# A change to a kernel

A Trainium2 kernel in raw Bass. Each change is traced through the code before it is run; then its result is given, and at the end why.

## The inputs

From the reference program:

~~~python
kernel_name = 'mk_adaln_ffn_d1_seqx_r4_e41378'
_drawn_inputs = setup_inputs
def setup_inputs(seed: int=0):
    np.random.seed(seed)
    _w = jnp.asarray
    def _rec_inputs():
        import jax
        import jax.numpy as jnp
        _rk = jax.random.key(seed)
        x = -7.109e-05 + 0.9999 * jax.random.normal(jax.random.fold_in(_rk, 1), (128, 64, 1024), jnp.float32)
        _lenS = 64 - jax.random.randint(jax.random.fold_in(_rk, 7), (128,), 0, max(1, 64 // 4) + 1, jnp.int32)
        _lenS2 = 64 - jax.random.randint(jax.random.fold_in(_rk, 8), (128,), 0, max(1, 64 // 4) + 1, jnp.int32)
        itok_B_0_15 = jax.random.randint(jax.random.fold_in(_rk, 11), (128,), 0, 16, jnp.int32)
        return (x, itok_B_0_15)
    x, itok_B_0_15 = _rec_inputs()
    def _L0_cond_setup():
        import jax, jax.numpy as jnp
        import numpy as np
        NUM_CONDITIONS = 16
        IN_CH = 64
        OUT_CH = 64
        B = 64
        T = 1024
        key = jax.random.key(seed)
        k_x, k_w, k_c = jax.random.split(key, 3)
        x = jax.random.normal(k_x, (B, IN_CH, T), dtype=jnp.float32)
        bound = float(np.sqrt(6.0 / IN_CH))
        weights = jax.random.uniform(k_w, (NUM_CONDITIONS, IN_CH, OUT_CH), dtype=jnp.float32, minval=-bound, maxval=bound)
        condition = jax.random.randint(k_c, (B,), 0, NUM_CONDITIONS, dtype=jnp.int64)
        return {'x': x, 'weights': weights, 'condition': condition}
    _L0_cond_all = _L0_cond_setup()
    _L0_cond_in = {k: v for k, v in _L0_cond_all.items() if k in ('weights',)}
    del _L0_cond_all
    def _L0_ffn_setup():
        import jax, jax.numpy as jnp
        import numpy as np
        FP8_MAX = 448.0
        EPS = 1e-12
        key = jax.random.key(seed)
        k1, k2 = jax.random.split(key)
        x = jax.random.normal(k1, (4, 512, 1024), dtype=jnp.float32)
        weight = jax.random.normal(k2, (1024, 1024), dtype=jnp.float32) * 0.02
        bias = jnp.zeros((1024,), dtype=jnp.float32)
        return {'x': x, 'weight': weight, 'bias': bias}
    _L0_ffn_all = _L0_ffn_setup()
    _L0_ffn_in = {k: v for k, v in _L0_ffn_all.items() if k in ('weight', 'bias')}
    del _L0_ffn_all
    return {'x': x, 'itok_B_0_15': itok_B_0_15, 'L0_cond_weights': _L0_cond_in['weights'], 'L0_ffn_weight': _L0_ffn_in['weight'], 'L0_ffn_bias': _L0_ffn_in['bias']}
def setup_inputs(seed=0):
    import zlib
    import numpy as np
    out = dict(_drawn_inputs(seed))
    spreads = {'L0_ffn_bias': (0.0, 0.1)}
    factors = {}
    for name, (base, spread) in spreads.items():
        noise = np.random.default_rng([zlib.crc32(name.encode()), seed]).standard_normal(out[name].shape)
        drawn = base * np.exp(spread * noise) if base else spread * noise
        out[name] = jnp.asarray(drawn.astype(out[name].dtype))
    for name, factor in factors.items():
        out[name] = (out[name] * factor).astype(out[name].dtype)
    return out
~~~

## The kernel

This version passes the check below. Lines that stand in the diff are not repeated here, as marked.

~~~python
import concourse.bass as bass
from concourse import mybir
from contextlib import ExitStack
F32 = mybir.dt.float32
F16 = mybir.dt.float16
I16 = mybir.dt.int16
I32 = mybir.dt.int32
ALU = mybir.AluOpType
ACT = mybir.ActivationFunctionType
AX_X = mybir.AxisListType.X
P = 128
BANK = 512
# ... lines 13 to 19 stand in the diff
    O, _ = ffn_w.shape
    PAIRS = B * C // P
    TC = T // P
# ... lines 23 to 35 stand in the diff
        def sem(name):
            return ctx.enter_context(nc.semaphore(name))
        x_ring = sb("x_ring", [P, RING, T], F32)
        y_keep = sb("y_keep", [P, KEEP * T], F32)
# ... lines 40 to 73 stand in the diff
        s_chain = sem("dve_chain")
        s_pmax = sem("partition_max_ready")
        s_pmaxt = sem("partition_max_transposed")
        s_row = sem("scale_row_ready")
        s_rowb = sem("scale_row_bcast")
        s_scal = sem("scales_ready")
# ... lines 80 to 299 stand in the diff
            def link(ins):
                done[0] += 1
                ins.then_inc(s_chain, 1)
# ... lines 303 to 309 stand in the diff
                if col:
                    link(last)
# ... lines 312 to 356 stand in the diff
            with dve.Fori(0, TURNS - 1) as turn:
                for r in range(RING):
# ... lines 359 to 369 stand in the diff
    from concourse.bass_utils import run_bass_kernel_spmd
    inputs = {"x": x, "cond": itok_B_0_15, "cond_w": L0_cond_weights, "ffn_w": L0_ffn_weight, "ffn_b": L0_ffn_bias}
    nc = bacc.Bacc("TRN2", target_bir_lowering=False, num_devices=1)
    arrays, args = {}, []
    for name, a in inputs.items():
        a = np.ascontiguousarray(a)
        arrays[f"in_{name}"] = a
        args.append(nc.dram_tensor(f"in_{name}", a.shape, mybir.dt.from_np(a.dtype), kind="ExternalInput").ap())
    out = nc.dram_tensor("out", arrays["in_x"].shape, F32, kind="ExternalOutput").ap()
    adaln_ffn_kernel(nc, *args, out)
    result = run_bass_kernel_spmd(nc, [arrays], core_ids=[0])
    return result.results[0]["out"]
~~~

## The check

Each version is built for the chip and then run in the instruction-level simulator with its race detector on. The run must end, and the outputs must be finite and agree with the reference within bounds. A version can fail by a data race, a semaphore race, a deadlock, NaN or inf, wrong values, a read of memory that it has not written, or a refusal by the build. The simulator fills memory that was never written with NaN and refuses most reads of bytes that still belong to an earlier tile.

## Change 1, to the kernel above

~~~diff
--- before.py
+++ after.py
@@ -13,7 +13,8 @@
 Q_MAX = 448.0
 EPS = 1e-12
 RING = 8
-KEEP = 32
+SELS = 4
+KEEP = 36
 def adaln_ffn_kernel(nc: bass.Bass, x, cond, cond_w, ffn_w, ffn_b, out):
     B, C, T = x.shape
     NCOND, _, D = cond_w.shape
@@ -23,13 +24,20 @@
     OC = O // P
     LATE = PAIRS - KEEP
     HALVES = O // BANK
-    assert 2 * C == P and D == C and T == TC * P and O == HALVES * BANK
-    KTURNS, LTURNS, TURNS = KEEP // RING, LATE // RING, PAIRS // RING
-    assert KEEP % RING == 0 and LATE % RING == 0 and LTURNS > 1 and KTURNS >= 4
-    assert 2 * TC * D == 2 * BANK and T == 2 * BANK and OC == RING and OC % LTURNS == 0
+    TURNS = PAIRS // RING
+    MIXED = LATE // (RING // 2)
+    GROUPS = PAIRS // SELS
+    assert 2 * C == P and D == C and T == 2 * BANK and O == HALVES * BANK and OC == RING
+    SCALE_AT = 8
+    assert LATE % SELS == 0 and RING == 2 * SELS and MIXED == TURNS - 1 and KEEP - 2 * RING >= SCALE_AT + 3 * SELS
     x_rows = x.rearrange("b c t -> (b c) t")
     out_rows = out.rearrange("b c t -> (b c) t")
-    cond_w_rows = cond_w.rearrange("k c d -> c k d")
+    def is_late(turn, r):
+        return turn != MIXED and r % 2 == 1
+    def pair_at(turn, r):
+        if isinstance(turn, int) and turn == MIXED:
+            return PAIRS - RING + r
+        return turn * SELS + (r // 2 if r % 2 else LATE + r // 2)
     with ExitStack() as ctx:
         def sb(name, shape, dt):
             return ctx.enter_context(nc.sbuf_tensor(name, shape, dt))
@@ -40,34 +48,39 @@
         w_qt = sb("w_qt", [P, TC, O], F16)
         bias = sb("bias", [P, O], F32)
         w_all = sb("w_all", [P, NCOND, D], F32)
-        w_sel = sb("w_sel", [P, RING, P], F32)
-        q_int = sb("q_int", [P, 2, T], I16)
-        x_q = sb("x_q", [P, 2, T], F16)
-        ident = sb("ident", [P, P], F32)
-        ident16 = sb("ident16", [P, P], F16)
-        ones = sb("ones", [1, P], F32)
-        bias_row = sb("bias_row", [1, O], F32)
-        cond_raw = sb("cond_raw", [1, B], I32)
+        w_sel = sb("w_sel", [P, SELS, P], F32)
+        x_q = sb("x_q", [P, 2, T], I16)
         cond_in = sb("cond_in", [1, B], I32)
         w_max = sb("w_max", [P, OC], F32)
         y_max = sb("y_max", [P, PAIRS], F32)
         part_max = sb("part_max", [P, 2], F32)
         scal_row = sb("scal_row", [1, 8], F32)
         scal = sb("scal", [P, 4], F32)
-        w_at = (KEEP - 2 * RING) * T
+        consts = x_q[:, :, :].rearrange("p b t -> p (b t)").bitcast(F32)
+        ident = consts[:, 0:P]
+        ident16 = consts[:, P:P + P // 2].bitcast(F16)
+        ones = consts[0:1, 2 * P:3 * P]
+        bias_row = y_keep[0:1, 0:O]
+        cond_raw = y_keep[0:1, O:O + B].bitcast(I32)
+        RAW = KEEP - 2 * RING
+        w_at = RAW * T
         half = OC * T // 2
         w_raw = y_keep[:, w_at:w_at + 2 * half].rearrange("p (c t) -> p c t", c=OC)
         w_int = y_keep[:, w_at + 2 * half:w_at + 3 * half].bitcast(I16)
         w_q = y_keep[:, w_at + 3 * half:w_at + 4 * half].bitcast(F16)
         ps_y = ctx.enter_context(nc.psum_tensor("ps_y", [P, 2, T], F32))
-        ps_o = ctx.enter_context(nc.psum_tensor("ps_o", [P, 2, HALVES * BANK], F32))
-        s_small = sem("small_loaded")
+        ps_o = ctx.enter_context(nc.psum_tensor("ps_o", [P, 2, O], F32))
+        max_row = ps_y[0:1, 1, 0:P]
+        scal_all = ps_y[:, 1, BANK:BANK + 4]
+        s_biasrow = sem("bias_row_loaded")
+        s_cond = sem("cond_ready")
+        s_wcond = sem("cond_w_loaded")
         s_wload = sem("w_loaded")
         s_xload = [sem(f"x_loaded{r}") for r in range(RING)]
         s_stored = [sem(f"out_stored{r}") for r in range(RING)]
         s_zero = sem("consts_zeroed")
+        s_ones = sem("ones_ready")
         s_const = sem("consts_ready")
-        s_cond = sem("cond_ready")
         s_sel = sem("w_sel_ready")
         s_bcast = sem("bias_bcast")
         s_bias = sem("bias_ready")
@@ -80,220 +93,224 @@
         s_wint = sem("w_rounded")
         s_wclip = sem("w_clipped")
         s_wtr = sem("w_transposed")
-        s_wqt = sem("w_qt_ready")
+        s_round = sem("y_rounded")
+        s_biased = sem("x_plus_bias_ready")
+        s_xq = sem("x_q_ready")
         s_y = sem("y_done")
         s_yred = sem("y_reduced")
         s_ycopy = sem("y_copied")
-        s_round = sem("y_rounded")
-        s_biased = sem("x_plus_bias_ready")
-        s_xq = sem("x_q_ready")
+        s_wqt = sem("w_qt_ready")
         s_main = sem("product_done")
         s_fin = sem("out_ready")
         block = ctx.enter_context(nc.Block())
         @block.sync
         def _(sp):
-            sp.dma_start(cond_raw[:, :], cond.rearrange("(a b) -> a b", a=1)).then_inc(s_cond, 16)
+            sp.dma_start(bias_row, ffn_b.rearrange("(a o) -> a o", a=1)).then_inc(s_biasrow, 16)
+            sp.dma_start(cond_raw, cond.rearrange("(a b) -> a b", a=1)).then_inc(s_cond, 16)
             for h in range(2):
-                sp.dma_start(w_all[h * C:(h + 1) * C, :, :], cond_w_rows).then_inc(s_small, 16)
-            sp.dma_start(bias_row[:, :], ffn_b.rearrange("(a o) -> a o", a=1)).then_inc(s_small, 16)
+                sp.dma_start(w_all[h * C:(h + 1) * C, :, :], cond_w.rearrange("k c d -> c k d")).then_inc(s_wcond, 16)
             def load_x(turn, r):
                 sp.wait_ge(s_y, turn * RING + (r + 1))
                 sp.dma_start(x_ring[:, r, :], x_rows[bass.ds((turn * RING + r) * P, P), :]
                              ).then_inc(s_xload[r], 16)
-            per_turn = OC // LTURNS
-            with sp.Fori(0, LTURNS) as turn:
+            with sp.Fori(0, OC // 2) as turn:
                 for r in range(RING):
                     load_x(turn, r)
-                    if (r + 1) % (RING // per_turn) == 0:
-                        c = turn * per_turn + r // (RING // per_turn)
+                    if r % 4 == 3:
+                        c = turn * 2 + r // 4
                         sp.dma_start(y_keep[:, bass.ds(c * T + w_at, T)],
                                      ffn_w[bass.ds(c * P, P), :]).then_inc(s_wload, 16)
-            with sp.Fori(LTURNS, TURNS) as turn:
+            with sp.Fori(OC // 2, TURNS) as turn:
                 for r in range(RING):
                     load_x(turn, r)
             for r in range(RING):
-                pair = LATE + r
+                pair = pair_at(0, r)
                 sp.wait_ge(s_y, PAIRS + r + 1)
                 sp.dma_start(x_ring[:, r, :], x_rows[pair * P:(pair + 1) * P, :]).then_inc(s_xload[r], 16)
-            def store(step, slot, pair):
-                sp.wait_ge(s_fin, 2 + step + 1)
-                sp.dma_start(out_rows[bass.ds(pair * P, P), :], x_ring[:, slot, :]).then_inc(s_stored[slot], 16)
-            def load(slot, pair, stores):
-                sp.wait_ge(s_stored[slot], 16 * stores)
-                sp.dma_start(x_ring[:, slot, :], x_rows[bass.ds(pair * P, P), :]).then_inc(s_xload[slot], 16)
-            for j in range(2):
-                store(j, j, LATE + j)
-            with sp.Fori(0, KTURNS - 1) as turn:
-                for r in range(RING):
-                    j = turn * RING + (r + 2)
-                    store(j, (r + 2) % RING, LATE + j)
-                    load(r, LATE + turn * RING + (RING + r), turn + 1)
-            for r in range(RING):
-                j = (KTURNS - 1) * RING + r + 2
-                store(j, (r + 2) % RING, LATE + j if j < KEEP else j - KEEP)
-                load(r, r, KTURNS)
-            with sp.Fori(0, LTURNS - 1) as turn:
-                for r in range(RING):
-                    j = turn * RING + (r + 2)
-                    store(KEEP + j, (r + 2) % RING, j)
-                    load(r, turn * RING + (RING + r), KTURNS + 1 + turn)
-            for j in range(PAIRS - RING + 2, PAIRS):
-                store(j, j % RING, j - KEEP)
-            for r in range(RING):
-                sp.wait_ge(s_stored[r], 16 * (TURNS))
+            def store(turn, r):
+                sp.wait_ge(s_fin, turn * RING + (2 + r + 1))
+                sp.dma_start(out_rows[bass.ds(pair_at(turn, r) * P, P), :], x_ring[:, r, :]
+                             ).then_inc(s_stored[r], 16)
+            def store_and_load(turn, r):
+                store(turn - 1 if r < 6 else turn, (r + 2) % RING)
+                sp.wait_ge(s_stored[r], turn * 16)
+                sp.dma_start(x_ring[:, r, :], x_rows[bass.ds(pair_at(turn, r) * P, P), :]).then_inc(s_xload[r], 16)
+            store(0, 0)
+            store(0, 1)
+            with sp.Fori(1, MIXED) as turn:
+                for r in range(RING):
+                    store_and_load(turn, r)
+            for r in range(RING):
+                store_and_load(MIXED, r)
+            for r in range(2, RING - 1):
+                store(MIXED, r)
+            for n in range(HALVES):
+                half_out = slice(n * BANK, (n + 1) * BANK)
+                sp.wait_ge(s_fin, 2 + PAIRS + n)
+                sp.dma_start(out_rows[(PAIRS - 1) * P:, half_out], x_ring[:, RING - 1, half_out]
+                             ).then_inc(s_stored[RING - 1], 16)
+            for r in range(RING):
+                sp.wait_ge(s_stored[r], 16 * (TURNS + (r == RING - 1)))
         @block.gpsimd
         def _(pool):
-            pool.memset(ident[:, :], 0.0).then_inc(s_zero, 1)
-            pool.memset(ident16[:, :], 0.0).then_inc(s_zero, 1)
+            pool.memset(ones, 1.0).then_inc(s_ones, 1)
             pool.memset(w_sel[:, :, :], 0.0).then_inc(s_zero, 1)
-            pool.memset(ones[:, :], 1.0).then_inc(s_const, 1)
+            pool.memset(ident, 0.0).then_inc(s_zero, 1)
+            pool.memset(ident16, 0.0).then_inc(s_zero, 1)
             pool.wait_ge(s_zero, 3)
             for m in (ident, ident16):
-                pool.affine_select(out=m[:, :], in_=m[:, :], compare_op=ALU.not_equal, fill=1.0, base=0,
+                pool.affine_select(out=m, in_=m, compare_op=ALU.not_equal, fill=1.0, base=0,
                                    pattern=[[-1, P]], channel_multiplier=1).then_inc(s_const, 1)
-            pool.wait_ge(s_const, 3)
-            pool.wait_ge(s_small, 48)
-            pool.wait_ge(s_cond, 17)
-            def select(turn, first_pair):
-                for r in range(RING):
-                    if r % 2 == 0:
+            def select(group, first_pair):
+                for q in range(SELS):
+                    if q % 2 == 0:
                         _, idx = nc.values_load_multi_w_load_instructions(
-                            cond_in[0:1, bass.ds((first_pair + r) * 2, 4)], engines=[mybir.EngineType.Pool],
+                            cond_in[0:1, bass.ds((first_pair + q) * 2, 4)], engines=[mybir.EngineType.Pool],
                             min_val=0, max_val=NCOND - 1,
                             skip_runtime_bounds_check_because="cond_in is clamped to the table's range")
-                    pool.wait_ge(s_y, turn * RING + (r + 1))
+                    pool.wait_ge(s_y, group * SELS + (RING - SELS + q + 1))
                     for h in range(2):
-                        last = pool.tensor_copy(w_sel[h * C:(h + 1) * C, r, h * D:(h + 1) * D],
-                                                w_all[h * C:(h + 1) * C, bass.ds(idx[2 * (r % 2) + h], 1), :]
+                        last = pool.tensor_copy(w_sel[h * C:(h + 1) * C, q, h * D:(h + 1) * D],
+                                                w_all[h * C:(h + 1) * C, bass.ds(idx[2 * (q % 2) + h], 1), :]
                                                 .rearrange("p a d -> p (a d)"))
                     last.then_inc(s_sel, 1)
-            with pool.Fori(0, LTURNS + 2) as turn:
-                select(turn, turn * RING)
-            pool.wait_ge(s_scal, 1)
-            pool.wait_ge(s_sel, (LTURNS + 2) * RING)
-            for c in range(OC):
-                pool.tensor_scalar(w_int[:, c * T:(c + 1) * T], w_raw[:, c, :], scal[:, 0:1], 0.0,
-                                   ALU.mult, ALU.add).then_inc(s_wint, 1)
-            pool.wait_ge(s_wint, OC)
-            with pool.Fori(LTURNS + 2, LTURNS + 3) as turn:
-                select(turn, turn * RING)
-            pool.wait_ge(s_sel, (LTURNS + 3) * RING)
-            for c in range(OC):
-                pool.tensor_scalar(w_q[:, c * T:(c + 1) * T], w_int[:, c * T:(c + 1) * T], Q_MAX, -Q_MAX,
-                                   ALU.min, ALU.max).then_inc(s_wclip, 1)
-            pool.wait_ge(s_wclip, OC)
-            with pool.Fori(LTURNS + 3, TURNS) as turn:
-                select(turn, turn * RING)
-            with pool.Fori(TURNS, TURNS + LTURNS) as turn:
-                select(turn, (turn - TURNS) * RING)
-        def y_of_pair(pe, turn, r, buf):
-            pe.wait_ge(s_sel, turn * RING + (r + 1))
+            pool.wait_ge(s_const, 2)
+            pool.wait_ge(s_wcond, 32)
+            pool.wait_ge(s_cond, 17)
+            first = (LATE + SCALE_AT) // SELS
+            with pool.Fori(0, first) as group:
+                select(group, group * SELS)
+            for n in range(3):
+                select(first + n, (first + n) * SELS)
+                pool.wait_ge(s_scal, 1)
+                pool.wait_ge(s_sel, (first + n + 1) * SELS)
+                for c in range(3 * n, min(3 * n + 3, OC)):
+                    pool.tensor_scalar(w_int[:, c * T:(c + 1) * T], w_raw[:, c, :], scal[:, 0:1], 0.0,
+                                       ALU.mult, ALU.add).then_inc(s_wint, 1)
+                pool.wait_ge(s_wint, min(3 * n + 3, OC))
+            with pool.Fori(first + 3, GROUPS) as group:
+                select(group, group * SELS)
+            with pool.Fori(GROUPS, GROUPS + LATE // SELS) as group:
+                select(group, (group - GROUPS) * SELS)
+        def y_of_pair(pe, group, r, sel, buf):
+            pe.wait_ge(s_sel, group * SELS + (sel + 1))
             for c in range(TC):
                 last = pe.matmul(ps_y[:, buf, c * P:(c + 1) * P], x_ring[:, r, c * P:(c + 1) * P],
-                                 w_sel[:, r, :], start=True, stop=True)
+                                 w_sel[:, sel, :], start=True, stop=True)
             last.then_inc(s_y, 1)
         def cross_partition_max(pe, col):
             pe.wait_ge(s_pmax, col + 1)
-            pe.transpose(ps_o[0:1, 0, 0:P], part_max[:, col:col + 1], ident[:, :]).then_inc(s_pmaxt, 1)
+            pe.transpose(max_row, part_max[:, col:col + 1], ident).then_inc(s_pmaxt, 1)
             pe.wait_ge(s_row, col + 1)
-            pe.matmul(ps_o[:, 1, 0:4], ones[:, :], scal_row[:, 4:8], start=True, stop=True).then_inc(s_rowb, 1)
+            pe.matmul(scal_all, ones, scal_row[:, 4:8], start=True, stop=True).then_inc(s_rowb, 1)
         @block.tensor
         def _(pe):
             pe.sem_inc(s_y, RING)
             pe.sem_inc(s_main, 2)
-            pe.wait_ge(s_const, 3)
-            pe.wait_ge(s_small, 48)
+            pe.wait_ge(s_ones, 1)
+            pe.wait_ge(s_biasrow, 16)
             for n in range(HALVES):
-                last = pe.matmul(ps_y[:, 0, n * BANK:(n + 1) * BANK], ones[:, :], bias_row[:, n * BANK:(n + 1) * BANK],
+                last = pe.matmul(ps_o[:, 0, n * BANK:(n + 1) * BANK], ones, bias_row[:, n * BANK:(n + 1) * BANK],
                                  start=True, stop=True)
             last.then_inc(s_bcast, 1)
+            def first_y(turn, r):
+                pe.wait_ge(s_xload[r], (turn + 1) * 16)
+                pe.wait_ge(s_yred, turn * RING + (r + 1))
+                y_of_pair(pe, 2 * turn + r // SELS, r, r % SELS, r % 2)
+            def kept_y(turn, r):
+                pe.wait_ge(s_xload[r], (turn + 1) * 16)
+                pe.wait_ge(s_ycopy, turn * RING + r + 1 - LATE)
+                y_of_pair(pe, 2 * turn + r // SELS, r, r % SELS, r % 2)
+            with pe.Fori(0, LATE // RING) as turn:
+                for r in range(RING):
+                    first_y(turn, r)
+            for r in range(LATE % RING):
+                first_y(LATE // RING, r)
+            pe.wait_ge(s_yred, 2 + LATE)
+            for p in range(LATE, LATE + SCALE_AT):
+                kept_y(p // RING, p % RING)
+            pe.wait_ge(s_ycopy, 2 + SCALE_AT)
+            cross_partition_max(pe, 0)
+            pe.wait_ge(s_scal, 1)
+            for r in range((LATE + SCALE_AT) % RING, RING):
+                kept_y((LATE + SCALE_AT) // RING, r)
+            with pe.Fori((LATE + SCALE_AT) // RING + 1, TURNS - 1) as turn:
+                for r in range(RING):
+                    kept_y(turn, r)
             pe.wait_ge(s_bias, 1)
-            with pe.Fori(0, LTURNS) as turn:
-                for r in range(RING):
-                    pe.wait_ge(s_xload[r], (turn + 1) * 16)
-                    pe.wait_ge(s_yred, turn * RING + (r + 1))
-                    y_of_pair(pe, turn, r, r % 2)
-            def kept_y(turn, r):
-                pe.wait_ge(s_xload[r], (turn + (LTURNS + 1)) * 16)
-                pe.wait_ge(s_ycopy, turn * RING + (r + 1))
-                y_of_pair(pe, turn + LTURNS, r, r % 2)
-            pe.wait_ge(s_yred, 2 + LATE)
-            for r in range(RING):
-                kept_y(0, r)
-            cross_partition_max(pe, 0)
-            with pe.Fori(1, KTURNS - 1) as turn:
-                for r in range(RING):
-                    kept_y(turn, r)
-            pe.wait_ge(s_scal, 1)
-            pe.wait_ge(s_wclip, OC)
+            pe.wait_ge(s_wclip, 1)
             for r in range(RING):
                 pe.wait_ge(s_wqt, r + 1)
                 for c in range(TC):
                     last = pe.matmul(ps_o[:, r % 2, c * P:(c + 1) * P], w_q[:, r * T + c * P:r * T + (c + 1) * P],
-                                     ident16[:, :], start=True, stop=True)
+                                     ident16, start=True, stop=True)
                 last.then_inc(s_wtr, 1)
-                kept_y(KTURNS - 1, r)
-            pe.wait_ge(s_wqt, 2 + OC)
+                kept_y(TURNS - 1, r)
+            pe.wait_ge(s_ycopy, 2 + KEEP)
             cross_partition_max(pe, 1)
-            def product(step, buf):
-                pe.wait_ge(s_fin, step + 1)
-                pe.wait_ge(s_xq, step + 3)
+            def product_half(buf, n, c):
+                half_out = slice(n * BANK, (n + 1) * BANK)
+                return pe.matmul(ps_o[:, buf, half_out], x_q[:, buf, c * P:(c + 1) * P].bitcast(F16),
+                                 w_qt[:, c, half_out], start=(c == 0), stop=(c == TC - 1))
+            def product_waits(turn, r):
+                pe.wait_ge(s_fin, turn * RING + (r + 1))
+                pe.wait_ge(s_xq, turn * RING + (r + 1))
+            def product(turn, r):
+                product_waits(turn, r)
                 for c in range(TC):
                     for n in range(HALVES):
-                        last = pe.matmul(ps_o[:, buf, n * BANK:(n + 1) * BANK], x_q[:, buf, c * P:(c + 1) * P],
-                                         w_qt[:, c, n * BANK:(n + 1) * BANK], start=(c == 0), stop=(c == TC - 1))
+                        last = product_half(r % 2, n, c)
                 last.then_inc(s_main, 1)
-            def late_y(turn, r):
-                pe.wait_ge(s_xload[r], (turn + (PAIRS + KEEP) // RING + 1) * 16)
-                pe.wait_ge(s_round, turn * RING + (KEEP + r - 1))
-                y_of_pair(pe, turn + TURNS, r, r % 2)
-            pe.wait_ge(s_ycopy, 2 + KEEP)
-            pe.wait_ge(s_scal, 2)
-            with pe.Fori(0, KTURNS - 1) as turn:
-                for r in range(RING):
-                    product(turn * RING + r, r % 2)
-            for r in range(RING):
-                if r == RING - 1:
-                    late_y(0, 0)
-                product(KEEP - RING + r, r % 2)
-            with pe.Fori(0, LTURNS - 1) as turn:
-                for r in range(RING):
-                    late_y(turn + (r + 1) // RING, (r + 1) % RING)
-                    product(turn * RING + (KEEP + r), r % 2)
-            for r in range(RING):
-                if r < RING - 1:
-                    late_y(LTURNS - 1, r + 1)
-                product(PAIRS - RING + r, r % 2)
+            pe.wait_ge(s_wqt, 2 + OC)
+            with pe.Fori(0, MIXED) as turn:
+                for r in range(RING):
+                    if is_late(0, r + 1):
+                        sel = r // 2
+                        pe.wait_ge(s_xload[r + 1], (turn + (TURNS + 1)) * 16)
+                        pe.wait_ge(s_round, turn * RING + (max(r - 2, 0)))
+                        y_of_pair(pe, turn + GROUPS, r + 1, sel, sel % 2)
+                    product(turn, r)
+            for r in range(RING - 1):
+                product(MIXED, r)
+            product_waits(MIXED, RING - 1)
+            for n in range(HALVES):
+                for c in range(TC):
+                    last = product_half((RING - 1) % 2, n, c)
+                last.then_inc(s_main, 1)
         @block.scalar
         def _(act):
             act.sem_inc(s_ycopy, 2)
             act.sem_inc(s_wqt, 2)
-            def copy_y(turn, r):
-                act.wait_ge(s_y, turn * RING + (RING + LATE + r + 1))
-                act.activation(y_keep[:, bass.ds((turn * RING + r) * T, T)], ps_y[:, r % 2, :], ACT.Copy
-                               ).then_inc(s_ycopy, 1)
-            with act.Fori(0, KTURNS - 2) as turn:
-                for r in range(RING):
-                    copy_y(turn, r)
+            def copy_y(n, parity):
+                act.wait_ge(s_y, n + (RING + LATE + 1))
+                act.activation(y_keep[:, bass.ds(n * T, T)], ps_y[:, parity, :], ACT.Copy).then_inc(s_ycopy, 1)
+            with act.Fori(0, RAW // 4) as four:
+                for q in range(4):
+                    copy_y(four * 4 + q, q % 2)
             act.wait_ge(s_wint, OC)
-            for r in range(RING):
-                copy_y(KTURNS - 2, r)
-            act.wait_ge(s_wclip, OC)
+            for n in range(RAW, RAW + RING):
+                copy_y(n, n % 2)
+            act.wait_ge(s_wclip, 1)
             for r in range(RING):
                 act.wait_ge(s_wtr, r + 1)
                 act.activation(w_qt[:, :, r * P:(r + 1) * P], ps_o[:, r % 2, :].rearrange("p (c o) -> p c o", c=TC),
                                ACT.Copy).then_inc(s_wqt, 1)
-                copy_y(KTURNS - 1, r)
+                copy_y(RAW + RING + r, r % 2)
+            def round_y(step, parity, y):
+                act.wait_ge(s_main, step + 1)
+                act.activation(x_q[:, parity, :], y, ACT.Copy, scale=scal[:, 1:2]).then_inc(s_round, 1)
+            def kept(n):
+                return y_keep[:, bass.ds(n * T, T)]
             act.wait_ge(s_scal, 2)
-            with act.Fori(0, KTURNS) as turn:
-                for r in range(RING):
-                    act.wait_ge(s_xq, turn * RING + (r + 1))
-                    act.activation(q_int[:, r % 2, :], y_keep[:, bass.ds((turn * RING + r) * T, T)], ACT.Copy, scale=scal[:, 1:2]).then_inc(s_round, 1)
-            with act.Fori(0, LTURNS) as turn:
-                for r in range(RING):
-                    act.wait_ge(s_xq, turn * RING + (KEEP + r + 1))
-                    act.wait_ge(s_y, turn * RING + (RING + PAIRS + r + 1))
-                    act.activation(q_int[:, r % 2, :], ps_y[:, r % 2, :], ACT.Copy, scale=scal[:, 1:2]).then_inc(s_round, 1)
+            with act.Fori(0, MIXED) as turn:
+                for r in range(RING):
+                    if is_late(0, r):
+                        act.wait_ge(s_y, turn * SELS + (RING + PAIRS + r // 2 + 1))
+                        round_y(turn * RING + r, r % 2, ps_y[:, (r // 2) % 2, :])
+                    else:
+                        round_y(turn * RING + r, r % 2, kept(turn * SELS + r // 2))
+            for r in range(RING):
+                round_y(PAIRS - RING + r, r % 2, kept(KEEP - RING + r))
         @block.vector
         def _(dve):
             done = [0]
@@ -303,7 +320,7 @@
                 dve.wait_ge(s_chain, done[0])
             def scales(col):
                 dve.wait_ge(s_pmaxt, col + 1)
-                link(dve.tensor_reduce(scal_row[:, col:col + 1], ps_o[0:1, 0, 0:P], axis=AX_X, op=ALU.max))
+                link(dve.tensor_reduce(scal_row[:, col:col + 1], max_row, axis=AX_X, op=ALU.max))
                 link(dve.tensor_scalar(scal_row[:, 2 + col:3 + col], scal_row[:, col:col + 1], 1.0 / Q_MAX, EPS,
                                        ALU.mult, ALU.max))
                 last = dve.reciprocal(scal_row[:, 4 + col:5 + col], scal_row[:, 2 + col:3 + col])
@@ -312,45 +329,50 @@
                     last = dve.tensor_tensor(scal_row[:, 6:7], scal_row[:, 2:3], scal_row[:, 3:4], ALU.mult)
                 last.then_inc(s_row, 1)
                 dve.wait_ge(s_rowb, col + 1)
-                dve.tensor_copy(scal[:, :], ps_o[:, 1, 0:4]).then_inc(s_scal, 1)
+                dve.tensor_copy(scal[:, :], scal_all).then_inc(s_scal, 1)
             dve.sem_inc(s_yred, 2)
-            dve.sem_inc(s_xq, 2)
             dve.sem_inc(s_fin, 2)
             link(dve.memset(scal_row[:, :], 0.0))
             dve.wait_ge(s_cond, 16)
-            dve.tensor_scalar(cond_in[:, :], cond_raw[:, :], 0.0, float(NCOND - 1), ALU.max, ALU.min).then_inc(s_cond, 1)
+            dve.tensor_scalar(cond_in[:, :], cond_raw, 0.0, float(NCOND - 1), ALU.max, ALU.min).then_inc(s_cond, 1)
             dve.wait_ge(s_bcast, 1)
-            dve.tensor_copy(bias[:, :], ps_y[:, 0, :]).then_inc(s_bias, 1)
-            with dve.Fori(0, LTURNS) as turn:
-                for r in range(RING):
-                    dve.wait_ge(s_y, turn * RING + (RING + r + 1))
-                    dve.tensor_reduce(y_max[:, bass.ds(turn * RING + r, 1)], ps_y[:, r % 2, :], axis=AX_X,
+            dve.tensor_copy(bias[:, :], ps_o[:, 0, :]).then_inc(s_bias, 1)
+            with dve.Fori(0, LATE // 2) as two:
+                for q in range(2):
+                    dve.wait_ge(s_y, two * 2 + (RING + q + 1))
+                    dve.tensor_reduce(y_max[:, bass.ds(two * 2 + q, 1)], ps_y[:, q, :], axis=AX_X,
                                       op=ALU.max, apply_absolute_value=True).then_inc(s_yred, 1)
             dve.wait_ge(s_wload, 16 * OC)
             link(dve.tensor_reduce(w_max[:, :], w_raw, axis=AX_X, op=ALU.max, apply_absolute_value=True))
             dve.tensor_reduce(part_max[:, 0:1], w_max[:, :], axis=AX_X, op=ALU.max).then_inc(s_pmax, 1)
+            def reduce_kept(n):
+                dve.wait_ge(s_ycopy, n + (2 + 1))
+                dve.tensor_reduce(y_max[:, bass.ds(n + LATE, 1)], y_keep[:, bass.ds(n * T, T)], axis=AX_X,
+                                  op=ALU.max, apply_absolute_value=True).then_inc(s_yred, 1)
+            with dve.Fori(0, 4) as n:
+                reduce_kept(n)
             scales(0)
-            with dve.Fori(0, KTURNS) as turn:
-                for r in range(RING):
-                    dve.wait_ge(s_ycopy, turn * RING + (2 + r + 1))
-                    dve.tensor_reduce(y_max[:, bass.ds(turn * RING + (LATE + r), 1)],
-                                      y_keep[:, bass.ds((turn * RING + r) * T, T)], axis=AX_X,
-                                      op=ALU.max, apply_absolute_value=True).then_inc(s_yred, 1)
+            with dve.Fori(4, RAW) as n:
+                reduce_kept(n)
+            dve.wait_ge(s_wint, OC)
+            dve.tensor_scalar(w_q[:, :], w_int[:, :], -Q_MAX, Q_MAX, ALU.max, ALU.min).then_inc(s_wclip, 1)
+            with dve.Fori(RAW, KEEP) as n:
+                reduce_kept(n)
             dve.wait_ge(s_yred, 2 + PAIRS)
             dve.tensor_reduce(part_max[:, 1:2], y_max[:, :], axis=AX_X, op=ALU.max).then_inc(s_pmax, 1)
             scales(1)
             dve.wait_ge(s_scal, 2)
             def clip(step, buf):
                 dve.wait_ge(s_round, step + 1)
-                dve.wait_ge(s_main, step + 1)
-                dve.tensor_scalar(x_q[:, buf, :], q_int[:, buf, :], -Q_MAX, Q_MAX, ALU.max, ALU.min).then_inc(s_xq, 1)
+                dve.tensor_scalar(x_q[:, buf, :].bitcast(F16), x_q[:, buf, :], -Q_MAX, Q_MAX, ALU.max, ALU.min
+                                  ).then_inc(s_xq, 1)
             def add_bias(turn, r):
-                dve.wait_ge(s_xload[r], (turn + TURNS + 1) * 16)
+                dve.wait_ge(s_xload[r], (turn + (TURNS + 1)) * 16)
                 dve.tensor_tensor(x_ring[:, r, :], x_ring[:, r, :], bias[:, :], ALU.add).then_inc(s_biased, 1)
-            def finish(step, r):
-                dve.wait_ge(s_main, step + 3)
+            def finish(step, r, part=slice(0, O), more=0):
+                dve.wait_ge(s_main, step + (3 + more))
                 dve.wait_ge(s_biased, step + 1)
-                dve.scalar_tensor_tensor(x_ring[:, r, :], ps_o[:, r % 2, :], scal[:, 2:3], x_ring[:, r, :],
+                dve.scalar_tensor_tensor(x_ring[:, r, part], ps_o[:, r % 2, part], scal[:, 2:3], x_ring[:, r, part],
                                          ALU.mult, ALU.add).then_inc(s_fin, 1)
             clip(0, 0)
             add_bias(0, 0)
@@ -359,11 +381,12 @@
                     clip(turn * RING + (r + 1), (r + 1) % 2)
                     add_bias(turn + (r + 1) // RING, (r + 1) % RING)
                     finish(turn * RING + r, r)
-            for r in range(RING):
-                if r < RING - 1:
-                    clip(PAIRS - RING + r + 1, (r + 1) % 2)
-                    add_bias(TURNS - 1, r + 1)
+            for r in range(RING - 1):
+                clip(PAIRS - RING + r + 1, (r + 1) % 2)
+                add_bias(TURNS - 1, r + 1)
                 finish(PAIRS - RING + r, r)
+            for n in range(HALVES):
+                finish(PAIRS - 1, RING - 1, slice(n * BANK, (n + 1) * BANK), n)
 def kernel(x, itok_B_0_15, L0_cond_weights, L0_ffn_weight, L0_ffn_bias):
     import numpy as np
     import concourse.bacc as bacc
~~~

### Trace

1. Hunks in order.
 - Constants: KEEP 36, SELS 4. With B=128, C=64, T=1024: PAIRS 64, LATE 28, TURNS 8, MIXED 7, GROUPS 16, RAW 20, SCALE_AT 8.
 - Allocation: w_sel drops to 4 slots. `q_int` goes; x_q becomes I16 and hosts ident, ident16, ones. bias_row and cond_raw move into y_keep slots 0 and 1. `max_row` and `scal_all` move to ps_y buffer 1.
 - sync: new semaphores s_biasrow, s_wcond; weight loads; interleaved pair order; last store split.
 - gpsimd: groups of four, w_int in three pieces, w_q clip removed.
 - tensor: first_y, kept_y, scales at pair 36, interleaved late y, last product split.
 - scalar: rounds into x_q. vector: w_q clip, in-place clip, split last finish.

2. Asserts and space. LATE%4=0, MIXED=28//4=7=TURNS-1, 36-16=20>=8+12. SBUF per partition: x_ring 32768, y_keep 147456, w_qt 16384, bias 4096, w_all 4096, w_sel 2048, x_q 4096, small tiles 512+32+256+8+32+16=856. The total is 211800. The Trainium skill's SBUF page gives about 208 KiB usable, so about 1,200 bytes remain. PSUM: two tensors of four banks, all eight.

3. Constants inside x_q. ident is bytes 0-511, ident16 512-767, ones 1024-1535 on partition 0, all in buffer 0 (2048 bytes). PE no longer waits on s_const; can a transpose read ident early? Pool runs `pool.wait_ge(s_const, 2)` before any select, and PE has waited s_sel before its first transpose. ones has s_ones. The first overwrite is round_y(0) after `act.wait_ge(s_scal, 2)`; that follows s_rowb 2, the last matmul using ones, which comes after all ident and ident16 matmuls on PE. The TensorE page says matmuls complete in program order. The line that protects the bytes is the s_scal wait.

4. bias_row and cond_raw. copy_y(0) and (1) need s_y>=37 and 38, which PE posts after the bias broadcast. cond_raw's reader posts s_cond 17, which Pool awaits before s_sel, which PE awaits. Both reads precede the overwrites.

5. Weight staging. w_raw is slots 20-27, w_int 28-31, w_q 32-35; w_at+4*half=36T, the exact end. Copies 20-27 wait s_wint 8; copies 28-35 wait s_wclip 1. Slot 32+k holds w_q chunks 2k and 2k+1 and is written at r=4+k after s_wtr>=5+k. For k=3 that is 8, chunks 6 and 7 done. DVE's wait for s_wint 8 also orders Pool's reads of scal before scales(1) rewrites it.

6. w_sel with four slots. Group g, lane q waits s_y>=4g+q+5; s_y starts at 8, so that means pair 4(g-1)+q done. Group 0 asks for 5..8, met at once; group 16 asks for 69..72, pairs 60..63; group 22 follows the late count. PE waits group*4+sel+1, and group=2*turn+r//4 matches. The last cond_in slice ends at 62*2+4=128.

7. First pass. first_y covers 24 pairs in three turns, then 24..27; each waits s_yred so that pair-2 is reduced. `pe.wait_ge(s_yred, 2 + LATE)` closes the handover to ACT. kept_y at pair 28+n waits s_ycopy>=n+1, with two preloaded: copies through n-2. At pair 36, s_ycopy>=10 means all eight copies are done, so ps_y buffer 1 is free for max_row and scal_all. They lie in different banks, and `pe.wait_ge(s_scal, 1)` precedes pair 37's overwrite.

8. Does the scale block deadlock? Pool's group 9 asks for at most s_y 44, pairs to 35, which PE finishes before cross_partition_max(0). DVE needs 28 reductions, all w loads (s_y at most 32) and four kept copies. Group 11 needs s_y<=52, pairs to 43. Copy 20 waits for s_wint 8, whose last part follows group 11. DVE's clip needs copies through 19 only. PE reaches `pe.wait_ge(s_wclip, 1)` after pair 55, needing copies through 25, available after s_wint. No cycle appears.

9. Bias in ps_o buffer 0 is read by DVE; `pe.wait_ge(s_bias, 1)` now precedes the weight transposes, the next writers. ACT's w_qt reads are closed by s_wqt>=10 before products.

10. Late y and ps_y. Slots 1,3,5,7 use buffers 0,1,0,1, and ACT's `(r // 2) % 2` agrees. In turn 0, slot 3 goes into buffer 1 while s_round>=0 gives nothing: is DVE's read of scal_all ordered? product(0,0) earlier waited s_xq>=1, posted after scal was copied. Slot 5 waits s_round>=2, step 1's read; slot 7 waits 4, step 3's; next turn's slots 1 and 3 wait 8, covering steps 5 and 7. ACT's wait is 73+4*turn+r//2, matching PE's count.

11. x_ring in place. add_bias(turn, slot 1) could overwrite x under the late product. It follows clip(step) on DVE, which waits s_round step+1, and ACT's late round waited for that s_y. The read is complete.

12. x_q in place. clip no longer waits s_main, but round_y waits s_main>=step+1, i.e. product step-2 finished, and clip waits that round. Input I16 and output F16 start at the same address with the same 2-byte width, so no element overlaps another. The dropped two preloads on s_xq match product's change from step+3 to step+1.

13. Stores and reloads. Turns 0..6 place pairs 28+4t+r/2 in even slots and 4t+r//2 in odd ones; turn 7 places 56..63. kept indices follow: 4t+r//2, then 28+r. Final-pass loads are the ninth onward, matching `(turn + (TURNS + 1)) * 16`. Load slot 6 of turn 1 lies behind store(1,0), finish step 8, needing slots 0 and 1 of turn 1, already loaded. Load slot 7 lies behind finish 9, needing slot 2. PE's late slot 1 needs s_round 8, round step 7, needing products through 5 only. No cycle.

14. Tail. PE posts s_main 66 and 67 for the halves; finish waits 63+3 and 63+4. DVE reads one bank while PE writes the other. s_fin reaches 66, 67, which the two stores wait for. s_stored[7] gets 7+2=9 increments of 16, matching the final wait; only the total is awaited with both in flight.

15. Weighing. No access was left open. The riskiest new sharing is the constants inside x_q, closed by `act.wait_ge(s_scal, 2)`; next is scal_all under the late y, closed by product(0,0)'s s_xq wait. The tight SBUF total is the remaining exposure. A pass is expected.

Verdict before the run: it passes the check (chance of passing: 88 in 100).

### Result

The version passed the check.

## Why change 1 passed

A near version deadlocked:

~~~text
DeadlockException: Deadlock detected!
simulate(): machine quiescent with 6 timeline(s) still parked — deadlock:
  Core 0: PE waits for ACT, ACT waits for PL, PL waits for PE.
  The program has branches, so an instruction said to be still to come may never run.
  Core 0: PE is stuck at I-1636 (RegisterAlu, just before kernel.py:197): y_copied (Sem140) is 22 and must be >= 23. ACT I-2329 (Activation, kernel.py:283) would add 1, but comes 1 instruction after I-2328, where ACT is stuck; 15 more instructions would add to it.
[cut]
~~~

From that version to this one (the hunks that bear on the fault; one other is left out):

~~~diff
--- before.py
+++ after.py
@@ -29,5 +29,6 @@
     GROUPS = PAIRS // SELS
     assert 2 * C == P and D == C and T == 2 * BANK and O == HALVES * BANK and OC == RING
-    assert LATE % SELS == 0 and RING == 2 * SELS and MIXED == TURNS - 1 and KEEP - 20 >= 2 * RING
+    SCALE_AT = 8
+    assert LATE % SELS == 0 and RING == 2 * SELS and MIXED == TURNS - 1 and KEEP - 2 * RING >= SCALE_AT + 3 * SELS
     x_rows = x.rearrange("b c t -> (b c) t")
     out_rows = out.rearrange("b c t -> (b c) t")
@@ -177,16 +178,16 @@
             pool.wait_ge(s_wcond, 32)
             pool.wait_ge(s_cond, 17)
-            first = (LATE + 12) // SELS
+            first = (LATE + SCALE_AT) // SELS
             with pool.Fori(0, first) as group:
                 select(group, group * SELS)
-            for n in range(OC // 2):
+            for n in range(3):
                 select(first + n, (first + n) * SELS)
                 pool.wait_ge(s_scal, 1)
                 pool.wait_ge(s_sel, (first + n + 1) * SELS)
-                for c in (2 * n, 2 * n + 1):
+                for c in range(3 * n, min(3 * n + 3, OC)):
                     pool.tensor_scalar(w_int[:, c * T:(c + 1) * T], w_raw[:, c, :], scal[:, 0:1], 0.0,
                                        ALU.mult, ALU.add).then_inc(s_wint, 1)
-                pool.wait_ge(s_wint, 2 * n + 2)
-            with pool.Fori(first + OC // 2, GROUPS) as group:
+                pool.wait_ge(s_wint, min(3 * n + 3, OC))
+            with pool.Fori(first + 3, GROUPS) as group:
                 select(group, group * SELS)
             with pool.Fori(GROUPS, GROUPS + LATE // SELS) as group:
@@ -227,10 +228,12 @@
                 first_y(LATE // RING, r)
             pe.wait_ge(s_yred, 2 + LATE)
-            for p in range(LATE, LATE + 12):
+            for p in range(LATE, LATE + SCALE_AT):
                 kept_y(p // RING, p % RING)
-            pe.wait_ge(s_ycopy, 2 + 12)
+            pe.wait_ge(s_ycopy, 2 + SCALE_AT)
             cross_partition_max(pe, 0)
             pe.wait_ge(s_scal, 1)
-            with pe.Fori((LATE + 12) // RING, TURNS - 1) as turn:
+            for r in range((LATE + SCALE_AT) % RING, RING):
+                kept_y((LATE + SCALE_AT) // RING, r)
+            with pe.Fori((LATE + SCALE_AT) // RING + 1, TURNS - 1) as turn:
                 for r in range(RING):
                     kept_y(turn, r)
~~~

The riskiest place is the ring of waits between Pool, PE and ACT. Copy 20 sits behind `act.wait_ge(s_wint, OC)`, and PE takes kept pair n only at s_ycopy n+1. With copies 0 to 19 and two preloads, s_ycopy stops at 22, so PE can finish kept pairs 0 to 21, which is s_y 58. Pool's last w_int chunk must therefore not wait for more than 58.

Here `for n in range(3)` starts at group 9, since `first = (LATE + SCALE_AT) // SELS`. Group 11 asks at most 4*11+3+5 = 52.

The near version had `first = (LATE + 12) // SELS` = 10 and `range(OC // 2)`, so the last two chunks followed group 13, whose lanes ask 57 to 60. Lane 2 needs 59 and is never met. The message agrees: y_copied is 22 and must be 23 (PE at kept pair 22), the next activation lies behind ACT's stuck instruction, and 15 more follow, copies 21 to 35. That I-2328 is the s_wint wait is likely; the message does not name it. The rule comes from the code's own waits.

The trace in hindsight. The forecast was right. Step 8 decided it: "Group 11 needs s_y<=52, pairs to 43. Copy 20 waits for s_wint 8, whose last part follows group 11." The recount gives 52 against a ceiling of 58, so six to spare. Step 2's total of 211800 recounts, and the build accepted the space. The result settles the tight space and the doubts over the shared x_q bytes as far as the simulator's race detector sees; those on a chip are not run. Step 15 ranked the constants and scal_all above the wait ring, where the near version in fact broke, though step 8 had already closed it.

To carry over. When one engine's work is interleaved with waits on another's progress, compute the highest count it asks for before its last increment, and compare it with the count the others can reach while still blocked on that increment.
